# A change to a kernel

A Trainium2 kernel in raw Bass. Each change is traced through the code before it is run; then its result is given, and at the end why.

## The inputs

The reference program's inputs, by name, type and shape:

~~~text
x: float32 [100000, 128]
src: int32 [50000]
dst: int32 [50000]
edge_weight: float32 [50000]
L0_gnn_weight: float32 [128, 128]
L0_gnn_bias: float32 [128]
L1_gnn_W: float32 [8, 128, 128]
L1_gnn_b: float32 [8, 128]
L2_gnn_W_self: float32 [128, 128]
L2_gnn_b_self: float32 [128]
L2_gnn_W_nb: float32 [128, 128]
L2_gnn_b_nb: float32 [128]
L2_gnn_gamma: float32 [128]
L2_gnn_beta: float32 [128]
L3_gnn_W_self: float32 [128, 128]
L3_gnn_b_self: float32 [128]
L3_gnn_W_neigh: float32 [128, 128]
L3_gnn_b_neigh: float32 [128]
~~~

## The kernel

This version passes the check below. Parts that the changes do not touch are left out, as marked.

~~~python
from contextlib import ExitStack, contextmanager
import concourse.bass as bass
from concourse import mybir
F32 = mybir.dt.float32
I32 = mybir.dt.int32
BF16 = mybir.dt.bfloat16
F16 = mybir.dt.float16
ALU = mybir.AluOpType
ACT = mybir.ActivationFunctionType
AX = mybir.AxisListType
P = 128
D = 128
GROUP = 256
BLOCK = 512
PER = BLOCK // P
# ... lines 16 to 21 stand in the diff
class Dims:
    def __init__(self, n_nodes, n_edges):
        self.N, self.E = n_nodes, n_edges
        self.NB = -(-(n_nodes + GROUP) // (BLOCK * SLOTS)) * SLOTS
        self.NP = self.NB * BLOCK
        self.NG = self.NP // GROUP
        self.NC = -(-n_edges // (P * RING)) * RING
        self.EP = self.NC * P
        self.KEY_PAD = self.NP - GROUP
        self.RB = self.NC // 4
        self.SP = 125
# ... lines 33 to 38 left out
class Memory:
    def __init__(self, nc, ctx, d):
        def sb(name, shape, dt):
            return ctx.enter_context(nc.sbuf_tensor(name, shape, dt))
        self.bank = [ctx.enter_context(nc.psum_tensor(f"bank{i}", [P, 512], F32)) for i in range(8)]
        self.iota_free = sb("iota_free", [P, 512], F32)
        self.iota_half = sb("iota_half", [P, 1024], F16)
        self.iota_part = sb("iota_part", [P, 1], F32)
        self.group_base = sb("group_base", [P, d.NG], F32)
        self.ident = sb("ident", [P, P], F32)
        self.before = sb("before", [P, P], F16)
        self.ones_half = sb("ones_half", [P, P], F16)
# ... lines 51 to 60 left out
        self.w_alpha = sb("w_alpha", [P, d.NC], F32)
        self.w_mean = sb("w_mean", [P, d.NC], F32)
# ... lines 63 to 67 left out
        self.s_ev_parts = sb("s_ev_parts", [P, d.NC, 3], BF16)
        self.end_dst = sb("end_dst", [1, d.NG], I32)
        self.end_src = sb("end_src", [1, d.NG], I32)
        self.w0 = sb("w0", [P, D], F32)
        self.w1 = sb("w1", [P, D], F32)
        self.w2s = sb("w2s", [P, D], F32)
        self.w2n = sb("w2n", [P, D], F32)
        self.w3s = sb("w3s", [P, D], F32)
        self.w3n = sb("w3n", [P, D], F32)
        self.b0 = sb("b0", [3, PER * D], BF16)
        self.b1 = sb("b1", [3, D], F32)
        self.b2 = sb("b2", [3, PER * D], BF16)
        self.b3 = sb("b3", [3, PER * D], BF16)
        self.gamma = sb("gamma", [P, PER, D], F32)
        self.beta = sb("beta", [P, PER, D], F32)
# ... lines 83 to 135 left out
def phase_weights(nc, d, m, a):
    with ExitStack() as ctx:
        take = ctx.enter_context(semaphores(nc))
        def sb(name, shape, dt):
            return ctx.enter_context(nc.sbuf_tensor(name, shape, dt))
        rel = sb("rel", [P, N_REL, D], F32)
        rel_b = sb("rel_b", [3, N_REL, D], F32)
        bias = sb("bias", [3, 5, D], F32)
# ... lines 144 to 157 left out
        def _(sp):
# ... lines 159 to 161 left out
            for k in range(3):
                sp.dma_start(rel_b[k:k + 1, :, :], a["L1_gnn_b"].unsqueeze(0)).then_inc(loaded, 16)
                for i, name in enumerate(biases):
                    sp.dma_start(bias[k:k + 1, i, :], a[name].unsqueeze(0)).then_inc(loaded, 16)
# ... lines 166 to 196 left out
def phase_edges(nc, d, m, a):
    with ExitStack() as ctx:
        take = ctx.enter_context(semaphores(nc))
        names = ["src", "dst", "edge_weight"]
        rows = [ctx.enter_context(nc.sbuf_tensor(f"rows_{n}", [P, 4, P], F32 if n == "edge_weight" else I32))
# ... lines 202 to 220 left out
        def _(dve):
            nc.vector.memset(rows[0][:], d.KEY_PAD)
            nc.vector.memset(rows[1][:], d.KEY_PAD)
            nc.vector.memset(rows[2][:], 0.0).then_inc(filled, 1)
            dve.wait_ge(loaded, 16 * 3 * len(pieces))
            nc.vector.tensor_copy(rows_f[0][:], rows[0][:])
            nc.vector.tensor_copy(rows_f[1][:], rows[1][:]).then_inc(as_float, 1)
# ... lines 228 to 230 left out
            nc.vector.tensor_copy(m.ev[:], m.bank[2][:, 0:d.NC]).then_inc(copied, 1)
# ... lines 232 to 246 left out
def phase_segments(nc, d, m, a, weights_dram):
    SP, SW = d.SP, d.SW
    with ExitStack() as ctx:
        take = ctx.enter_context(semaphores(nc))
        def sb(name, shape, dt=F32):
            return ctx.enter_context(nc.sbuf_tensor(name, shape, dt))
        def sem(name):
            return take(name)
        dst_i, prev_i, next_i = (sb(n, [SP, SW], I32) for n in ("sg_dst", "sg_prev", "sg_next"))
        ev = sb("sg_ev", [SP, SW])
        same_prev, same_next, ends = sb("same_prev", [SP, SW]), sb("same_next", [SP, SW]), sb("seg_ends", [SP, SW])
# ... lines 258 to 260 left out
        alpha, mean, rsq = sb("sg_alpha", [SP, SW]), sb("sg_mean", [SP, SW]), sb("sg_rsq", [SP, SW])
# ... lines 262 to 266 left out
        filled, loaded, step = sem("sg_filled"), sem("sg_loaded"), sem("sg_step")
        col_ready, row_done, row_ready, col_done = sem("sg_col_ready"), sem("sg_row_done"), sem("sg_row_ready"), sem("sg_col_done")
        shifted, expd, rooted, stored = sem("sg_shifted"), sem("sg_exp"), sem("sg_rooted"), sem("sg_stored")
        w_ready, reloaded, turned = sem("sg_w_ready"), sem("sg_reloaded"), sem("sg_turned")
        deg_ready = sem("sg_deg_ready")
# ... lines 272 to 276 left out
        def _(sp):
# ... lines 278 to 286 left out
            for i, tile in enumerate((rsq, alpha, mean)):
                sp.dma_start(weights_dram[i, :].rearrange("(p w) -> p w", w=SW), tile[:]).then_inc(stored, 16)
            sp.wait_ge(stored, 48)
# ... lines 290 to 294 left out
        def _(dve):
# ... lines 296 to 302 left out
            nc.vector.tensor_tensor(same_prev[:], dst_i[:], prev_i[:], ALU.is_equal)
            link(nc.vector.tensor_tensor(same_next[:], dst_i[:], next_i[:], ALU.is_equal))
            nc.vector.tensor_scalar(ends[:], same_next[:], -1.0, 1.0, ALU.mult, ALU.add)
            nc.vector.tensor_scalar(reset[:], same_prev[:], -1.0, BIG, ALU.add, ALU.mult)
# ... lines 307 to 311 left out
            link(nc.vector.tensor_scalar(whole[0:1, 2, :], whole[0:1, 0, :], -1.0, BIG, ALU.add, ALU.mult))
            def scan(k, out, data0, data1, op0, op1, row0, start, backwards):
# ... lines 314 to 318 left out
                first = 0 if backwards else 1
                nc.vector.tensor_tensor_scan(turn(over[0:1, k, first:first + SP]), turn(row0),
# ... lines 321 to 325 left out
            def total(k, out, inclusive):
                link(nc.vector.tensor_tensor(inclusive[:], inclusive[:], ends[:], ALU.mult))
                scan(k, out, same_next, inclusive, ALU.mult, ALU.add, whole[0:1, 1, :], 0.0, True)
            scan(0, work, reset, ev, ALU.add, ALU.max, whole[0:1, 2, :], -BIG, False)
            total(1, top, work)
            nc.vector.tensor_tensor(ex[:], ev[:], top[:], ALU.subtract).then_inc(shifted, 1)
            scan(2, work, same_prev, ones, ALU.mult, ALU.add, whole[0:1, 0, :], 0.0, False)
            total(3, mean, work)
            link(nc.vector.tensor_copy(work2[:], mean[:]))
            nc.vector.engine_nop().then_inc(deg_ready, 1)
            link(nc.vector.reciprocal(mean[:], work2[:]))
            dve.wait_ge(expd, 1)
            scan(4, work, same_prev, alpha, ALU.mult, ALU.add, whole[0:1, 0, :], 0.0, False)
            total(5, top, work)
            link(nc.vector.reciprocal(top[:], top[:]))
            link(nc.vector.tensor_tensor(alpha[:], alpha[:], top[:], ALU.mult))
            dve.wait_ge(rooted, 1)
            link(nc.vector.reciprocal(rsq[:], rsq[:]))
# ... lines 344 to 351 stand in the diff
            nc.scalar.activation(alpha[:], ex[:], ACT.Exp).then_inc(expd, 1)
            act.wait_ge(deg_ready, 1)
            nc.scalar.activation(rsq[:], work2[:], ACT.Sqrt).then_inc(rooted, 1)
        @block.tensor
        def _(pe):
            pe.wait_ge(col_ready, 2)
            nc.tensor.transpose(row_ps[0:1, 0:SP], cols[:, 0:1], m.ident[0:SP, 0:SP])
            nc.tensor.transpose(row_ps[0:1, SP:2 * SP], cols[:, 1:2], m.ident[0:SP, 0:SP]).then_inc(row_done, 2)
            for k in range(6):
                backwards = k % 2
# ... lines 362 to 367 left out
            for i in range(3):
                for k in range(4):
                    last = nc.tensor.transpose(m.bank[2 + i][:, k * d.RB:(k + 1) * d.RB], wrows[0:d.RB, i, k, :],
                                               m.ident[0:d.RB, 0:d.RB])
            last.then_inc(turned, 1)
def phase_histogram(nc, d, m, norm_dram, sorts):
    with ExitStack() as ctx:
        take = ctx.enter_context(semaphores(nc))
        def sb(name, shape, dt):
            return ctx.enter_context(nc.sbuf_tensor(name, shape, dt))
        def sem(name):
            return take(name)
        U = RING
# ... lines 381 to 391 left out
        built, used, step = sem("hist_built"), sem("hist_used"), sem("hist_step")
        at_least_one, rooted, table_ready, stored = sem("hist_max"), sem("hist_root"), sem("hist_table"), sem("hist_stored")
        hist = m.bank[0:-(-d.KH // 4)]
# ... lines 395 to 398 left out
        def _(dve):
            link = chain(dve, step)
            with dve.Fori(0, d.NC // U) as i:
                for u in range(U):
                    c, s = i * U + u, u % 2
                    col = bass.ds(c, 1)
                    dve.wait_ge(used, c + 1)
                    nc.vector.tensor_scalar(oh_tile[:, s, :], m.iota_half[:, 0:d.TILES], sorts.src_tile[:, col], None, ALU.is_equal)
                    nc.vector.tensor_scalar(oh_node[:, s, :], m.iota_half[:, 0:P], sorts.src_node[:, col], None, ALU.is_equal)
                    nc.vector.tensor_scalar(oh_src[:, s, :], m.iota_half[:, 0:d.NG], sorts.src_group[:, col], None, ALU.is_equal)
                    nc.vector.tensor_scalar(oh_dst[:, s, :], m.iota_half[:, 0:d.NG], sorts.dst_group[:, col], None, ALU.is_equal).then_inc(built, 1)
# ... lines 410 to 414 left out
            for k in range(2):
                last = nc.vector.tensor_tensor_scan(incl[:, k, :], m.bank[2 + k][:, 0:d.NG], zeros[:], 0.0, ALU.add, ALU.add)
# ... lines 417 to 428 left out
            dve.wait_ge(rooted, 1)
            nc.vector.reciprocal(deg_r[:], deg_r[:]).then_inc(table_ready, 1)
        @block.scalar
        def _(act):
            act.wait_ge(at_least_one, 1)
            nc.scalar.activation(deg_r[:], deg[:], ACT.Sqrt).then_inc(rooted, 1)
        @block.tensor
        def _(pe):
# ... lines 437 to 439 left out
            def chunk(c, s, first, last_one):
# ... lines 441 to 446 left out
                nc.tensor.matmul(m.bank[3][:, 0:d.NG], m.ones[:], oh_dst[:, s, :], start=first, stop=last_one).then_inc(used, 1)
# ... lines 448 to 455 left out
        def _(sp):
            sp.wait_ge(table_ready, 1)
            sp.dma_start(norm_dram.rearrange("(k r l) o -> r k (l o)", k=d.KH, l=P), deg_r[:]).then_inc(stored, 16)
            sp.wait_ge(stored, 16)
class Sorts:
    def __init__(self, nc, ctx, d):
        def sb(name, shape, dt=F32):
            return ctx.enter_context(nc.sbuf_tensor(name, shape, dt))
# ... lines 464 to 491 left out
def phase_rank(nc, d, m, s, norm_dram):
    with ExitStack() as ctx:
        take = ctx.enter_context(semaphores(nc))
        def sb(name, shape, dt):
            return ctx.enter_context(nc.sbuf_tensor(name, shape, dt))
        def sem(name):
            return take(name)
        one_hot = sb("rank_hot", [P, 4, d.NG], F16)
# ... lines 500 to 503 left out
        hot_built, ranked, read = sem("rank_built"), sem("rank_ready"), sem("rank_read")
        index_staged = sem("norm_index_staged")
        past_wait = sem("norm_past_wait")
        gathered = [sem(f"norm_gathered{u}") for u in range(RING)]
        counted, copied, step = sem("rank_counted"), sem("norm_copied"), sem("rank_step")
        block = ctx.enter_context(nc.Block())
        @block.vector
        def _(dve):
            link = chain(dve, step)
            def build(c, slot):
                wait_from(dve, read, c - 3)
                nc.vector.tensor_scalar(one_hot[:, slot, :], m.iota_half[:, 0:d.NG], s.src_group[:, bass.ds(c, 1)], None,
                                        ALU.is_equal).then_inc(hot_built, 1)
            def count(c, slot):
                dve.wait_ge(hot_built, c + 1)
                wait_from(dve, counted, c)
                wait_from(dve, ranked, c - 2)
                nc.vector.tensor_tensor(s.earlier[:, (slot + 1) % 4, :], s.earlier[:, slot, :], one_hot[:, slot, :],
                                        ALU.add).then_inc(counted, 1)
            def extract(c, slot):
                dve.wait_ge(ranked, c + 1)
                wait_from(dve, read, c - 3)
                nc.vector.scalar_tensor_tensor(unused[:, slot, :], m.bank[slot][:, 0:d.NG], 1.0, one_hot[:, slot, :], ALU.mult, ALU.mult,
                                               accum_out=s.place[:, bass.ds(c, 1)]).then_inc(read, 1)
# ... lines 528 to 555 left out
            dve.wait_ge(copied, d.NC // RING)
            nc.vector.tensor_tensor(m.w_gcn[:], norm_out[:], m.w_in[:], ALU.mult)
        @block.tensor
        def _(pe):
            def chunk(c, slot):
                pe.wait_ge(hot_built, c + 1)
# ... lines 562 to 572 left out
        def _(pool):
            with pool.Fori(0, d.NC // RING) as i:
                nc.gpsimd.tensor_copy(index[:], m.row_src[:, bass.ds(i * RING, RING)]).then_inc(index_staged, 1)
                pool.wait_ge(index_staged, i + 1)
                pool.sem_inc(past_wait, 1)
                for u in range(RING):
                    nc.gpsimd.indirect_dma_start(
                        out=norms[:, u:u + 1], out_offset=None, in_=norm_dram,
                        in_offset=bass.IndirectOffsetOnAxis(ap=index[:, u:u + 1], axis=0)).then_inc(gathered[u], 16)
                for u in range(RING):
                    pool.wait_ge(gathered[u], (i + 1) * 16)
                nc.gpsimd.tensor_copy(norm_out[:, bass.ds(i * RING, RING)], norms[:]).then_inc(copied, 1)
                pool.wait_ge(copied, i + 1)
                pool.sem_inc(past_wait, 1)
def phase_scatter(nc, d, m, s, sorted_dram):
    with ExitStack() as ctx:
        take = ctx.enter_context(semaphores(nc))
        def sb(name, shape, dt):
            return ctx.enter_context(nc.sbuf_tensor(name, shape, dt))
        def sem(name):
            return take(name)
# ... lines 594 to 597 left out
        staged, past_wait = sem("record_staged"), sem("record_past_wait")
        scattered = [[sem(f"scattered{h}_{u}") for u in range(RING)] for h in range(2)]
        all_done, loaded, step = sem("scatter_done"), sem("sorted_loaded"), sem("sorted_step")
        block = ctx.enter_context(nc.Block())
        rounds = d.NC // RING
        @block.gpsimd
        def _(pool):
            def send(i, h, k):
                nc.gpsimd.tensor_copy(index[:, h, :], s.target[:, bass.ds(i * RING, RING)])
                nc.gpsimd.tensor_copy(sent[:, h, :, :], m.records[:, bass.ds(i * RING, RING), :]).then_inc(staged, 1)
                pool.wait_ge(staged, i + 1)
                pool.sem_inc(past_wait, 1)
                for u in range(RING):
                    nc.gpsimd.indirect_dma_start(
                        out=sorted_dram, out_offset=bass.IndirectOffsetOnAxis(ap=index[:, h, u:u + 1], axis=0),
                        in_=sent[:, h, u, :], in_offset=None).then_inc(scattered[h][u], 16)
            def landed(h, k):
                for u in range(RING):
# ... lines 616 to 634 left out
        def _(dve):
# ... lines 636 to 640 left out
            link(nc.vector.tensor_copy(m.s_ev_parts[:, :, 0], m.s_ev[:]))
            link(nc.vector.tensor_tensor(rest[:], m.s_ev[:], m.s_ev_parts[:, :, 0], ALU.subtract))
            link(nc.vector.tensor_copy(m.s_ev_parts[:, :, 1], rest[:]))
            link(nc.vector.tensor_tensor(m.s_ev_parts[:, :, 2], rest[:], m.s_ev_parts[:, :, 1], ALU.subtract))
GCN, REL, ATT, SAGE = "gcn", "rel", "att", "sage"
class At:
    def __init__(self, k, u, lag=0):
        self.k = k + (u - lag) // SLOTS
        self.u = (u - lag) % SLOTS
        self.b = self.k * SLOTS + self.u
        self.pair = self.u % 2
def over_blocks(engine, d, lags, body):
    def known(step):
        def at(lag):
            here = At(step // SLOTS, step % SLOTS, lag)
            return here if 0 <= here.b < d.NB else None
        body(at)
    for step in range(2 * SLOTS):
        known(step)
    with engine.Fori(2, d.NB // SLOTS - 1) as k:
        for u in range(SLOTS):
            body(lambda lag: At(k, u, lag))
    for step in range(d.NB - SLOTS, d.NB + lags):
        known(step)
def wait_from(engine, semaphore, value):
    if not isinstance(value, int) or value > 0:
# ... lines 667 to 675 stand in the diff
        def sb(name, shape, dt=F32):
            return ctx.enter_context(nc.sbuf_tensor(f"{kind}_{name}", shape, dt))
        def sem(name):
# ... lines 679 to 687 stand in the diff
        y = sb("y", [P, SLOTS, PER, D])
        out = sb("out", [P, SLOTS, PER, D])
        stats = sb("stats", [P, SLOTS, PER, 6])
# ... lines 691 to 696 stand in the diff
            own = sb("own", [P, SLOTS, PER, D])
            u_ = sb("u", [P, SLOTS, PER, D])
            t_ = sb("t", [P, SLOTS, PER, D])
            xb = sb("xb", [P, SLOTS, PER, D])
            agg_norm = sb("agg_norm", [P, SLOTS, PER])
            inv = sb("inv", [P, SLOTS, PER])
            moments_u = sb("moments_u", [P, SLOTS, PER, 2])
            mean_sq = sb("mean_sq", [P, SLOTS, PER])
            u_norm = sb("u_norm", [P, SLOTS, PER])
            s_ = sb("s", [P, SLOTS, PER])
            s_sq = sb("s_sq", [P, SLOTS, PER])
# ... lines 708 to 719 stand in the diff
        agg_summed, agg_copied = sem("agg_summed"), sem("agg_copied")
# ... lines 721 to 733 stand in the diff
        own_ps = m.bank[5:7]
        ev_ps = m.bank[6:8]
        norm_ps = m.bank[7]
        block = ctx.enter_context(nc.Block())
        def slot(c):
            return bass.ds(c % RING, 1)
        def part(c, k):
            return parts[:, bass.ds(c % RING * n_parts + k, 1), :].rearrange("p s f -> p (s f)")
        def flat(ap):
            return ap.rearrange("p j f -> p (j f)")
        @block.gpsimd
        def _(pool):
            pool.sem_inc(raw_free, RING)
            half = RING // 2
            def gather(i, h):
                nc.gpsimd.tensor_copy(index[:, h * half:(h + 1) * half],
                                      row[:, bass.ds(i * RING + h * half, half)]).then_inc(index_staged, 1)
                pool.wait_ge(index_staged, i * 2 + h + 1)
                for u in range(h * half, (h + 1) * half):
                    pool.wait_ge(raw_free, i * RING + u + 1)
                    pool.sem_inc(past_wait, 1)
                    nc.gpsimd.indirect_dma_start(
                        out=raw[:, u, :], out_offset=None, in_=x_in,
                        in_offset=bass.IndirectOffsetOnAxis(ap=index[:, u:u + 1], axis=0)).then_inc(gathered[u], 16)
            def pass_on(i, h):
                for u in range(h * half, (h + 1) * half):
# ... lines 760 to 764 left out
            with pool.Fori(1, d.NC // RING) as i:
# ... lines 766 to 769 left out
            pass_on(d.NC // RING - 1, 1)
        @block.sync
        def _(sp):
            def body(at):
                here = at(0)
                if here:
                    wait_from(sp, x_used, here.b - SLOTS + 1)
                    rows = x_in.shape[0]
                    if isinstance(here.b, int) and (here.b + 1) * BLOCK > rows:
                        p = (rows - here.b * BLOCK) // PER
                        sp.dma_start(flat(x[0:p, here.u, :, :]), x_in[here.b * BLOCK:rows, :].rearrange(
                            "(p j) f -> p (j f)", j=PER)).then_inc(x_loaded[here.u], 16)
                    else:
                        sp.dma_start(flat(x[:, here.u, :, :]), x_in[bass.ds(here.b * BLOCK, BLOCK), :].rearrange(
                            "(p j) f -> p (j f)", j=PER)).then_inc(x_loaded[here.u], 16)
                here = at(out_lag)
                if here:
                    sp.wait_ge(normed, here.b + 1)
                    if isinstance(here.b, int) and (here.b + 1) * BLOCK > rows_out:
                        p = (rows_out - here.b * BLOCK) // PER
                        sp.dma_start(x_out[here.b * BLOCK:rows_out, :].rearrange("(p j) f -> p (j f)", j=PER),
                                     flat(out[0:p, here.u, :, :])).then_inc(stored[here.u], 16)
                    else:
                        sp.dma_start(x_out[bass.ds(here.b * BLOCK, BLOCK), :].rearrange("(p j) f -> p (j f)", j=PER),
                                     flat(out[:, here.u, :, :])).then_inc(stored[here.u], 16)
            over_blocks(sp, d, out_lag, body)
            for u in range(SLOTS):
                sp.wait_ge(stored[u], 16 * (d.NB // SLOTS))
# ... lines 798 to 804 stand in the diff
                act.wait_ge(pairs_done, c + g + 1)
                nc.scalar.activation(part(c, 0), raw[:, slot(c), :].rearrange("p s f -> p (s f)"), ACT.Copy,
                                     scale=weight[:, bass.ds(c, 1)]).then_inc(hi_done, 1)
            high(0, 0)
# ... lines 809 to 820 stand in the diff
                    if transposed:
                        act.wait_ge(x_turned, here.b + 1)
                        wait_from(act, y_ready, here.b - 1)
                        nc.scalar.copy(xt[:, q, :], xt_ps[:]).then_inc(xt_copied, 1)
                    act.wait_ge(agg_summed, here.b + 1)
                    wait_from(act, y_ready, here.b - 1)
# ... lines 827 to 834 stand in the diff
                    wait_from(act, summed, here.b - SLOTS + 1)
                    nc.scalar.activation(agg_norm[:, here.u, :], norm_ps[:, 0:PER], ACT.Sqrt).then_inc(agg_rooted, 1)
                    nc.scalar.copy(flat(own[:, here.u, :, :]), own_ps[here.pair][:]).then_inc(own_copied, 1)
                here = at(4)
                if here and att:
                    act.wait_ge(var_ready, here.b + 1)
                    nc.scalar.activation(root_var[:, here.u, :], s_var[:, here.u, :], ACT.Sqrt, bias=m.eps_col[:]).then_inc(var_rooted, 1)
# ... lines 842 to 883 stand in the diff
                    dve.wait_ge(y_ready, here.b + 1)
                    dve.wait_ge(x_loaded[here.u], (here.k + 1) * 16)
                    if kind == ATT:
                        dve.wait_ge(agg_rooted, here.b + 1)
                        dve.wait_ge(own_copied, here.b + 1)
                        nc.vector.tensor_scalar(inv[:, here.u, :], agg_norm[:, here.u, :], NORM_EPS, None, ALU.add).then_inc(step, 1)
                        nc.vector.tensor_tensor(flat(xb[:, here.u, :, :]), flat(x[:, here.u, :, :]), flat(m.beta[:]), ALU.add).then_inc(x_used, 1)
                        dve.wait_ge(step, here.b * 5 + 1)
                        nc.vector.reciprocal(inv[:, here.u, :], inv[:, here.u, :]).then_inc(step, 1)
                        dve.wait_ge(step, here.b * 5 + 2)
                        for j in range(PER):
                            last = nc.vector.scalar_tensor_tensor(u_[:, here.u, j, :], y_ps[here.pair][:, j * D:(j + 1) * D],
                                                                  inv[:, here.u, j:j + 1], own[:, here.u, j, :], ALU.mult, ALU.add)
# ... lines 897 to 954 stand in the diff
                    else:
                        dve.wait_ge(summed, here.b + 1)
# ... lines 957 to 1006 stand in the diff
                    pe.wait_ge(pairs_done, pe.snap(chunk) + (here.b * 2 + 2 + RING))
                    pe.sem_inc(agg_summed, 1)
                    if transposed:
                        pe.wait_ge(x_loaded[here.u], (here.k + 1) * 16)
                        wait_from(pe, xt_copied, here.b)
                        for j in range(PER):
                            last = nc.tensor.transpose(xt_ps[:, j * P:(j + 1) * P], x[:, here.u, j, :], m.ident[:])
                        last.then_inc(x_turned, 1)
                here = at(1)
                if here:
                    q = here.pair
                    sums = y_ps[q]
                    pe.wait_ge(agg_copied, here.b + 1)
                    wait_from(pe, summed, here.b - 1)
                    aggT = [agg[:, q, j:BLOCK:PER] for j in range(PER)]
                    xT = [xt[:, q, j * P:(j + 1) * P] for j in range(PER)]
                    if kind == GCN or kind == SAGE:
                        nc.tensor.matmul(sums[:], m.ones[0:3, :], (m.b0 if kind == GCN else m.b3)[:], start=True, stop=False)
                    if att:
                        nc.tensor.matmul(own_ps[q][:], m.ones[0:3, :], m.b2[:], start=True, stop=False)
                    for j in range(PER):
                        window = slice(j * D, (j + 1) * D)
                        if kind == GCN:
                            last = nc.tensor.matmul(sums[:, window], aggT[j], m.w0[:], start=False, stop=j == PER - 1)
                        elif kind == REL:
                            nc.tensor.matmul(sums[:, window], ev_sum[:, q, j:BLOCK:PER], m.b1[:], start=True, stop=False)
                            last = nc.tensor.matmul(sums[:, window], aggT[j], m.w1[:], start=False, stop=True)
                        elif kind == SAGE:
# ... lines 1035 to 1039 left out
                    if att:
                        wait_from(pe, agg_rooted, here.b)
                        for j in range(PER):
                            last = nc.tensor.matmul(norm_ps[:, j:j + 1], square[:, q, j:BLOCK:PER], m.ones_col[:], start=True, stop=True)
                    last.then_inc(y_ready, 1)
            over_blocks(pe, d, 1, body)
# ... lines 1046 to 1048 left out
def program(nc, *args):
# ... lines 1050 to 1055 left out
    x1 = nc.dram_tensor("x1_scratch", [d.NP, D], F32).ap()
    x2 = nc.dram_tensor("x2_scratch", [d.NP, D], F32).ap()
    with ExitStack() as ctx:
# ... lines 1059 to 1071 left out
        phase_layer(nc, d, m, REL, x1, x2, d.NP, m.s_row, m.s_key, m.s_ev, m.end_src)
        phase_layer(nc, d, m, ATT, x2, x1, d.NP, *by_dst, m.w_alpha, m.end_dst)
# ... lines 1074 to 1088 left out
~~~

## The check

Each version is built for the chip and then run in the instruction-level simulator with its race detector on. The run must end, and the outputs must be finite and agree with the reference within bounds. A version can fail by a data race, a semaphore race, a deadlock, NaN or inf, wrong values, a read of memory that it has not written, or a refusal by the build. The simulator fills memory that was never written with NaN and refuses most reads of bytes that still belong to an earlier tile.

## Change 1, to the kernel above

~~~diff
--- before.py
+++ after.py
@@ -16,6 +16,7 @@
 RING = 8
 SLOTS = 4
 BIG = 1.0e30
+HALF_SCALE = 2048.0
 LN_EPS = 1e-5
 NORM_EPS = 1e-9
 N_REL = 8
@@ -344,8 +345,8 @@
             nc.vector.engine_nop().then_inc(w_ready, 1)
             dve.wait_ge(turned, 1)
             nc.vector.tensor_copy(m.w_in[:], m.bank[2][:, 0:d.NC])
-            nc.vector.tensor_copy(m.w_alpha[:], m.bank[3][:, 0:d.NC])
-            nc.vector.tensor_copy(m.w_mean[:], m.bank[4][:, 0:d.NC])
+            nc.vector.tensor_scalar(m.w_alpha[:], m.bank[3][:, 0:d.NC], HALF_SCALE, None, ALU.mult)
+            nc.vector.tensor_scalar(m.w_mean[:], m.bank[4][:, 0:d.NC], HALF_SCALE, None, ALU.mult)
         @block.scalar
         def _(act):
             act.wait_ge(shifted, 1)
@@ -667,9 +668,15 @@
         engine.wait_ge(semaphore, value)
 def phase_layer(nc, d, m, kind, x_in, x_out, rows_out, row, key, weight, ends):
     att, transposed = kind == ATT, kind in (ATT, SAGE)
-    n_parts = 4 if kind == REL else 3
+    n_sums = 2 if kind in (ATT, SAGE) else 3
+    part_type = F16 if n_sums == 2 else BF16
+    unscale = 1.0 / HALF_SCALE if n_sums == 2 else 1.0
+    n_parts = 4 if kind == REL else n_sums
     node_lag = 3 if att else 2
-    norm_lag = 5 if att else 3
+    stats_lag = 4 if att else 2
+    root_lag = stats_lag + 1
+    scale_lag = root_lag + 1
+    norm_lag = scale_lag + 1
     out_lag = norm_lag + 1
     with ExitStack() as ctx:
         take = ctx.enter_context(semaphores(nc))
@@ -679,9 +686,9 @@
             return take(f"{kind}_{name}")
         index = sb("index", [P, RING], I32)
         raw = sb("raw", [P, RING, D])
-        parts = sb("parts", [P, RING * n_parts, D], BF16)
-        resid = sb("resid", [P, RING, D])
-        hot = sb("hot", [P, RING, GROUP], BF16)
+        parts = sb("parts", [P, RING * n_parts, D], part_type)
+        resid = sb("resid", [P, RING, D]) if n_sums == 3 else None
+        hot = sb("hot", [P, RING, GROUP], part_type)
         x = sb("x", [P, SLOTS, PER, D])
         agg = sb("agg", [P, 2, BLOCK])
         xt = sb("xt", [P, 2, BLOCK])
@@ -691,6 +698,7 @@
         moments = sb("moments", [P, SLOTS, PER, 2])
         root = sb("root", [P, SLOTS, PER])
         scale = sb("scale", [P, SLOTS, PER])
+        shift = sb("shift", [P, SLOTS, PER])
         ev_sum = sb("ev_sum", [3, 2, BLOCK]) if kind == REL else None
         if att:
             square = sb("square", [P, 2, BLOCK])
@@ -708,12 +716,14 @@
             s_var = sb("s_var", [P, SLOTS, PER])
             root_var = sb("root_var", [P, SLOTS, PER])
             k_ = sb("k", [P, SLOTS, PER])
-            shift = sb("shift", [P, SLOTS, PER])
+            shift_u = sb("shift_u", [P, SLOTS, PER])
+            stats_u = sb("stats_u", [P, SLOTS, PER, 6])
         past_wait, past_dve_wait = sem("past_wait"), sem("past_dve_wait")
         index_staged = sem("index_staged")
         gathered = [sem(f"gathered{u}") for u in range(RING)]
         raw_ready, raw_free = sem("raw_ready"), sem("raw_free")
-        hi_done, mid_done, parts_ready = sem("hi_done"), sem("mid_done"), sem("parts_ready")
+        hi_done, mid_done = sem("hi_done"), sem("mid_done")
+        low_done = sem("low_done") if n_sums == 3 else None
         hot_built, pairs_done = sem("hot_built"), sem("pairs_done")
         x_loaded = [sem(f"x_loaded{u}") for u in range(SLOTS)]
         stored = [sem(f"stored{u}") for u in range(SLOTS)]
@@ -721,13 +731,13 @@
         x_turned, xt_copied = sem("x_turned"), sem("xt_copied")
         y_ready, summed = sem("y_ready"), sem("summed")
         x_used = sem("x_used") if att else summed
-        stats_done, moments_done, rooted, scaled, normed = (sem(n) for n in (
-            "stats_done", "moments_done", "rooted", "scaled", "normed"))
+        stats_done, moments_done, rooted, inverted, scaled, normed = (sem(n) for n in (
+            "stats_done", "moments_done", "rooted", "inverted", "scaled", "normed"))
         zeroed, step = sem("zeroed"), sem("step")
         if att:
             own_copied, agg_rooted, mean_ready, u_rooted = sem("own_copied"), sem("agg_rooted"), sem("mean_ready"), sem("u_rooted")
-            var_ready, var_rooted, k_ready, t_ready, t_scaled = (sem(n) for n in (
-                "var_ready", "var_rooted", "k_ready", "t_ready", "t_scaled"))
+            k_step, var_ready, var_rooted, k_ready, t_ready, t_scaled = (sem(n) for n in (
+                "k_step", "var_ready", "var_rooted", "k_ready", "t_ready", "t_scaled"))
         agg_ps = m.bank[0:2]
         y_ps = m.bank[2:4]
         xt_ps = m.bank[4]
@@ -798,7 +808,7 @@
         @block.scalar
         def _(act):
             chunk = act.alloc_register(f"{kind}_act_chunk")
-            end = act.alloc_register(f"{kind}_act_end")
+            end = [act.alloc_register(f"{kind}_act_end{i}") for i in range(2 * SLOTS)]
             act.reg_mov(chunk, 0)
             def high(c, g):
                 act.wait_ge(raw_ready, c + 1)
@@ -809,12 +819,12 @@
             def body(at):
                 here = at(0)
                 if here:
+                    if here.u == 0:
+                        act.reg_load(end, ends[0:1, bass.ds(here.b * 2, 2 * SLOTS)])
                     for h in range(2):
-                        g = here.b * 2 + h
-                        act.reg_load(end, ends[0:1, bass.ds(g, 1)])
-                        with act.While(lambda: act.snap(chunk) < act.snap(end)):
+                        with act.While(lambda: act.snap(chunk) < act.snap(end[here.u * 2 + h])):
                             act.reg_add(chunk, chunk, 1)
-                            high(act.snap(chunk), g)
+                            high(act.snap(chunk), here.b * 2 + h)
                 here = at(1)
                 if here:
                     q = here.pair
@@ -827,8 +837,8 @@
                     if kind == REL:
                         nc.scalar.copy(ev_sum[:, q, :], ev_ps[q][0:3, :])
                     if att:
-                        nc.scalar.activation(square[:, q, :], agg_ps[q][:], ACT.Square)
-                    nc.scalar.copy(agg[:, q, :], agg_ps[q][:]).then_inc(agg_copied, 1)
+                        nc.scalar.activation(square[:, q, :], agg_ps[q][:], ACT.Square, scale=unscale)
+                    nc.scalar.activation(agg[:, q, :], agg_ps[q][:], ACT.Copy, scale=unscale).then_inc(agg_copied, 1)
                 here = at(2)
                 if here and att:
                     act.wait_ge(y_ready, here.b + 1)
@@ -842,42 +852,62 @@
                     act.wait_ge(k_ready, here.b + 1)
                     for j in range(PER):
                         last = nc.scalar.activation(t_[:, here.u, j, :], u_[:, here.u, j, :], ACT.Identity,
-                                                    bias=shift[:, here.u, j:j + 1], scale=k_[:, here.u, j:j + 1])
+                                                    bias=shift_u[:, here.u, j:j + 1], scale=k_[:, here.u, j:j + 1])
                     last.then_inc(t_ready, 1)
                 here = at(3)
                 if here and att:
                     act.wait_ge(mean_ready, here.b + 1)
                     nc.scalar.activation(u_norm[:, here.u, :], mean_sq[:, here.u, :], ACT.Sqrt, scale=float(D)).then_inc(u_rooted, 1)
-                here = at(norm_lag - 1)
+                here = at(root_lag)
                 if here:
                     act.wait_ge(moments_done, here.b + 1)
                     nc.scalar.activation(root[:, here.u, :], moments[:, here.u, :, 1], ACT.Sqrt, bias=m.eps_col[:]).then_inc(rooted, 1)
-            over_blocks(act, d, norm_lag - 1, body)
+                here = at(norm_lag)
+                if here:
+                    act.wait_ge(scaled, here.b + 1)
+                    wait_from(act, stored[here.u], here.k * 16)
+                    for j in range(PER):
+                        last = nc.scalar.activation(out[:, here.u, j, :], y[:, here.u, j, :], ACT.Identity,
+                                                    bias=shift[:, here.u, j:j + 1], scale=scale[:, here.u, j:j + 1])
+                    last.then_inc(normed, 1)
+            over_blocks(act, d, norm_lag, body)
         @block.vector
         def _(dve):
             chunk = dve.alloc_register(f"{kind}_dve_chunk")
-            end = dve.alloc_register(f"{kind}_dve_end")
+            end = [dve.alloc_register(f"{kind}_dve_end{i}") for i in range(2 * SLOTS)]
             dve.reg_mov(chunk, 0)
             if kind == REL:
                 nc.vector.memset(parts[:, 3:RING * n_parts:n_parts, :], 0.0).then_inc(zeroed, 1)
                 dve.wait_ge(zeroed, 1)
-            def rest_of(c):
+            def low(c, between=lambda half: None):
+                rows = raw[:, slot(c), :].rearrange("p s f -> p (s f)")
+                dve.wait_ge(hi_done, c + 1)
+                if n_sums == 2:
+                    nc.vector.scalar_tensor_tensor(part(c, 1), rows, weight[:, bass.ds(c, 1)], part(c, 0), ALU.mult,
+                                                   ALU.subtract).then_inc(raw_free, 1)
+                    between(0)
+                    between(1)
+                    return
                 left = resid[:, slot(c), :].rearrange("p s f -> p (s f)")
-                dve.wait_ge(hi_done, c + 1)
-                nc.vector.scalar_tensor_tensor(left, raw[:, slot(c), :].rearrange("p s f -> p (s f)"), weight[:, bass.ds(c, 1)],
-                                               part(c, 0), ALU.mult, ALU.subtract).then_inc(raw_free, 1)
+                nc.vector.scalar_tensor_tensor(left, rows, weight[:, bass.ds(c, 1)], part(c, 0), ALU.mult,
+                                               ALU.subtract).then_inc(raw_free, 1)
+                if kind == REL:
+                    nc.vector.tensor_copy(part(c, 3)[:, 0:3], m.s_ev_parts[:, bass.ds(c, 1), :].rearrange("p c k -> p (c k)"))
+                between(0)
                 dve.wait_ge(raw_free, c + 1 + RING)
                 nc.vector.tensor_copy(part(c, 1), left).then_inc(mid_done, 1)
-                if kind == REL:
-                    nc.vector.tensor_copy(part(c, 3)[:, 0:3], m.s_ev_parts[:, bass.ds(c, 1), :].rearrange("p c k -> p (c k)"))
+                between(1)
                 dve.wait_ge(mid_done, c + 1)
-                nc.vector.tensor_tensor(part(c, 2), left, part(c, 1), ALU.subtract).then_inc(parts_ready, 1)
-            def one_hot(c, g):
+                nc.vector.tensor_tensor(part(c, 2), left, part(c, 1), ALU.subtract).then_inc(low_done, 1)
+            def one_hot(c, g, half):
+                to = slice(half * (GROUP // 2), (half + 1) * (GROUP // 2))
                 dve.wait_ge(pairs_done, c + g + 1)
-                nc.vector.tensor_scalar(hot[:, slot(c + g), :].rearrange("p s n -> p (s n)"), m.iota_half[:, 0:GROUP],
-                                        m.group_base[:, bass.ds(g, 1)], key[:, bass.ds(c, 1)], ALU.add,
-                                        ALU.is_equal).then_inc(hot_built, 1)
-            rest_of(0)
+                return nc.vector.tensor_scalar(hot[:, slot(c + g), to].rearrange("p s n -> p (s n)"), m.iota_half[:, to],
+                                               m.group_base[:, bass.ds(g, 1)], key[:, bass.ds(c, 1)], ALU.add, ALU.is_equal)
+            low(0)
+            def one_hots(c, g):
+                one_hot(c, g, 0)
+                one_hot(c, g, 1).then_inc(hot_built, 1)
             def body(at):
                 here = at(node_lag)
                 if here:
@@ -897,58 +927,68 @@
                         last.then_inc(summed, 1)
                         dve.wait_ge(summed, here.b + 1)
                         for j in range(PER):
-                            last = nc.vector.bn_stats(stats[:, here.u, j, :], u_[:, here.u, j, :])
+                            last = nc.vector.bn_stats(stats_u[:, here.u, j, :], u_[:, here.u, j, :])
                         last.then_inc(step, 1)
                         dve.wait_ge(step, here.b * 5 + 3)
                         dve.sem_inc(past_dve_wait, 1)
                         for j in range(PER):
-                            last = nc.vector.bn_aggr(moments_u[:, here.u, j, :], stats[:, here.u, j, :])
+                            last = nc.vector.bn_aggr(moments_u[:, here.u, j, :], stats_u[:, here.u, j, :])
                         last.then_inc(step, 1)
                         dve.wait_ge(step, here.b * 5 + 4)
                         mean, var = moments_u[:, here.u, :, 0], moments_u[:, here.u, :, 1]
                         nc.vector.tensor_tensor(mean_sq[:, here.u, :], mean, mean, ALU.mult).then_inc(step, 1)
                         dve.wait_ge(step, here.b * 5 + 5)
                         nc.vector.tensor_tensor(mean_sq[:, here.u, :], mean_sq[:, here.u, :], var, ALU.add).then_inc(mean_ready, 1)
-                    elif kind == SAGE:
+                    else:
+                        wait_from(dve, normed, here.b - SLOTS + 1)
+                    if kind == SAGE:
                         nc.vector.tensor_tensor(flat(y[:, here.u, :, :]), y_ps[here.pair][:], flat(x[:, here.u, :, :]),
                                                 ALU.add).then_inc(summed, 1)
-                    else:
+                    elif not att:
                         nc.vector.scalar_tensor_tensor(flat(y[:, here.u, :, :]), y_ps[here.pair][:], 0.0,
                                                        flat(x[:, here.u, :, :]), ALU.max, ALU.add).then_inc(summed, 1)
                 here = at(4)
                 if here and att:
                     mean, var = moments_u[:, here.u, :, 0], moments_u[:, here.u, :, 1]
                     dve.wait_ge(u_rooted, here.b + 1)
-                    nc.vector.tensor_scalar(s_[:, here.u, :], u_norm[:, here.u, :], 2.0 * NORM_EPS, None, ALU.add).then_inc(scaled, 1)
-                    dve.wait_ge(scaled, here.b * 5 + 1)
-                    nc.vector.reciprocal(s_[:, here.u, :], s_[:, here.u, :]).then_inc(scaled, 1)
-                    dve.wait_ge(scaled, here.b * 5 + 2)
-                    nc.vector.tensor_tensor(s_sq[:, here.u, :], s_[:, here.u, :], s_[:, here.u, :], ALU.mult).then_inc(scaled, 1)
-                    dve.wait_ge(scaled, here.b * 5 + 3)
+                    nc.vector.tensor_scalar(s_[:, here.u, :], u_norm[:, here.u, :], 2.0 * NORM_EPS, None, ALU.add).then_inc(k_step, 1)
+                    dve.wait_ge(k_step, here.b * 5 + 1)
+                    nc.vector.reciprocal(s_[:, here.u, :], s_[:, here.u, :]).then_inc(k_step, 1)
+                    dve.wait_ge(k_step, here.b * 5 + 2)
+                    nc.vector.tensor_tensor(s_sq[:, here.u, :], s_[:, here.u, :], s_[:, here.u, :], ALU.mult).then_inc(k_step, 1)
+                    dve.wait_ge(k_step, here.b * 5 + 3)
                     nc.vector.tensor_tensor(s_var[:, here.u, :], s_sq[:, here.u, :], var, ALU.mult).then_inc(var_ready, 1)
                 first = at(0)
                 if first:
+                    if first.u == 0:
+                        dve.reg_load(end, ends[0:1, bass.ds(first.b * 2, 2 * SLOTS)])
                     for h in range(2):
                         g = first.b * 2 + h
-                        dve.reg_load(end, ends[0:1, bass.ds(g, 1)])
-                        one_hot(dve.snap(chunk), g)
-                        with dve.While(lambda: dve.snap(chunk) < dve.snap(end)):
+                        one_hots(dve.snap(chunk), g)
+                        with dve.While(lambda: dve.snap(chunk) < dve.snap(end[first.u * 2 + h])):
                             dve.reg_add(chunk, chunk, 1)
                             c = dve.snap(chunk)
-                            rest_of(c)
-                            one_hot(c, g)
+                            def between(half):
+                                made = one_hot(c, g, half)
+                                if half:
+                                    made.then_inc(hot_built, 1)
+                            low(c, between)
                 if here and att:
                     dve.wait_ge(var_rooted, here.b + 1)
-                    nc.vector.reciprocal(k_[:, here.u, :], root_var[:, here.u, :]).then_inc(scaled, 1)
-                    dve.wait_ge(scaled, here.b * 5 + 4)
-                    nc.vector.tensor_tensor(k_[:, here.u, :], k_[:, here.u, :], s_[:, here.u, :], ALU.mult).then_inc(scaled, 1)
-                    dve.wait_ge(scaled, here.b * 5 + 5)
-                    nc.vector.scalar_tensor_tensor(shift[:, here.u, :], mean, -1.0, k_[:, here.u, :], ALU.mult, ALU.mult).then_inc(k_ready, 1)
+                    nc.vector.reciprocal(k_[:, here.u, :], root_var[:, here.u, :]).then_inc(k_step, 1)
+                    dve.wait_ge(k_step, here.b * 5 + 4)
+                    nc.vector.tensor_tensor(k_[:, here.u, :], k_[:, here.u, :], s_[:, here.u, :], ALU.mult).then_inc(k_step, 1)
+                    dve.wait_ge(k_step, here.b * 5 + 5)
+                    nc.vector.scalar_tensor_tensor(shift_u[:, here.u, :], mean, -1.0, k_[:, here.u, :], ALU.mult, ALU.mult).then_inc(k_ready, 1)
                     dve.wait_ge(t_ready, here.b + 1)
                     nc.vector.tensor_tensor(flat(t_[:, here.u, :, :]), flat(t_[:, here.u, :, :]), flat(m.gamma[:]), ALU.mult).then_inc(t_scaled, 1)
                     dve.wait_ge(t_scaled, here.b * 2 + 1)
+                    wait_from(dve, normed, here.b - SLOTS + 1)
                     nc.vector.tensor_tensor(flat(y[:, here.u, :, :]), flat(t_[:, here.u, :, :]), flat(xb[:, here.u, :, :]), ALU.add).then_inc(t_scaled, 1)
-                here = at(norm_lag - 1)
+                here, last_one = at(stats_lag), at(scale_lag)
+                if last_one:
+                    dve.wait_ge(rooted, last_one.b + 1)
+                    nc.vector.reciprocal(scale[:, last_one.u, :], root[:, last_one.u, :]).then_inc(inverted, 1)
                 if here:
                     if att:
                         dve.wait_ge(t_scaled, here.b * 2 + 2)
@@ -957,50 +997,49 @@
                     for j in range(PER):
                         last = nc.vector.bn_stats(stats[:, here.u, j, :], y[:, here.u, j, :])
                     last.then_inc(stats_done, 1)
+                if last_one:
+                    dve.wait_ge(inverted, last_one.b + 1)
+                    nc.vector.scalar_tensor_tensor(shift[:, last_one.u, :], moments[:, last_one.u, :, 0], -1.0,
+                                                   scale[:, last_one.u, :], ALU.mult, ALU.mult).then_inc(scaled, 1)
+                if here:
                     dve.wait_ge(stats_done, here.b + 1)
                     dve.sem_inc(past_dve_wait, 1)
                     for j in range(PER):
                         last = nc.vector.bn_aggr(moments[:, here.u, j, :], stats[:, here.u, j, :])
                     last.then_inc(moments_done, 1)
-                here = at(norm_lag)
-                if here:
-                    dve.wait_ge(rooted, here.b + 1)
-                    nc.vector.reciprocal(scale[:, here.u, :], root[:, here.u, :]).then_inc(zeroed, 1)
-                    wait_from(dve, stored[here.u], here.k * 16)
-                    dve.wait_ge(zeroed, here.b + 1 + (kind == REL))
-                    for j in range(PER):
-                        last = nc.vector.tensor_scalar(out[:, here.u, j, :], y[:, here.u, j, :], moments[:, here.u, j, 0:1],
-                                                       scale[:, here.u, j:j + 1], ALU.subtract, ALU.mult)
-                    last.then_inc(normed, 1)
-            over_blocks(dve, d, norm_lag, body)
+            over_blocks(dve, d, scale_lag, body)
         @block.tensor
         def _(pe):
             chunk = pe.alloc_register(f"{kind}_pe_chunk")
-            end = pe.alloc_register(f"{kind}_pe_end")
+            end = [pe.alloc_register(f"{kind}_pe_end{i}") for i in range(2 * SLOTS)]
             pe.reg_mov(chunk, 0)
             pe.sem_inc(pairs_done, RING)
             def pair(c, g, h, here, stop):
                 window = slice(h * GROUP, (h + 1) * GROUP)
                 one_hot = hot[:, slot(c + g), :].rearrange("p s n -> p (s n)")
                 pe.wait_ge(hot_built, c + g + 1)
-                pe.wait_ge(parts_ready, c + 1)
+                if n_sums == 3:
+                    pe.wait_ge(low_done, c + 1)
+                else:
+                    pe.wait_ge(raw_free, c + 1 + RING)
                 if kind == REL:
                     nc.tensor.matmul(ev_ps[here.pair][:, window], part(c, 3), one_hot, start=False, stop=stop)
-                for k in range(3):
+                for k in range(n_sums):
                     last = nc.tensor.matmul(agg_ps[here.pair][:, window], part(c, k), one_hot, start=False,
-                                            stop=stop and k == 2)
+                                            stop=stop and k == n_sums - 1)
                 last.then_inc(pairs_done, 1)
             def body(at):
                 here = at(0)
                 if here:
+                    if here.u == 0:
+                        pe.reg_load(end, ends[0:1, bass.ds(here.b * 2, 2 * SLOTS)])
                     wait_from(pe, agg_copied, here.b - 1)
                     for h in range(2):
                         g = here.b * 2 + h
-                        pe.reg_load(end, ends[0:1, bass.ds(g, 1)])
                         for sums in (agg_ps, ev_ps)[:1 + (kind == REL)]:
                             nc.tensor.matmul(sums[here.pair][:, h * GROUP:(h + 1) * GROUP], m.zeros[:, 0:P], m.zeros[:, 0:GROUP],
                                              start=True, stop=False)
-                        with pe.While(lambda: pe.snap(chunk) < pe.snap(end)):
+                        with pe.While(lambda: pe.snap(chunk) < pe.snap(end[here.u * 2 + h])):
                             pair(pe.snap(chunk), g, h, here, False)
                             pe.reg_add(chunk, chunk, 1)
                         pair(pe.snap(chunk), g, h, here, True)
~~~

### Trace

1. Hunks in order.
 - Constant `HALF_SCALE`.
 - `phase_segments`: `m.w_alpha` and `m.w_mean` are evacuated from banks 3 and 4 times 2048.
 - `phase_layer`: `n_sums` is 2 with F16 for ATT and SAGE, else 3 with BF16. Lags become 4/5/6/7/8 (stats, root, scale, norm, out) for ATT and 2/3/4/5/6 otherwise.
 - Buffers: `parts` and `hot` change dtype; `resid` becomes optional; `shift` serves all kinds; `shift_u` and `stats_u` are new.
 - Semaphores: `low_done` replaces `parts_ready`; `inverted` and `k_step` are new.
 - ACT: eight `end` registers, unscaling of `agg` and `square`, and the final normalisation into `out`.
 - DVE: `low`, half one-hots, `normed` waits, `shift` computation, `scaled` redefined.
 - PE: eight registers, a `raw_free` wait when `n_sums` is 2, two matmuls.

2. Scaling range. Could F16 overflow? ATT reads `x2`, a layer-norm output over 128 elements without gamma, so its magnitude is at most about sqrt(128) = 11.3. With alpha at most 1, 2048 * 11.3 is about 23200, below 65504. SAGE's call is left out; a mean weight is a reciprocal degree, also at most 1. High plus low F16 gives about 22 bits. The factor is removed in `agg` by `scale=unscale`, and in `square` before squaring, since an ACTIVATE applies the function to scale * in + bias (the Trainium skill, "ScalarE: Activation LUTs"). 1/2048 is exact. GCN and REL keep `unscale` 1.0 and their unscaled weights, so the values agree.

3. Parts. For `n_sums == 2`, DVE waits `hi_done >= c + 1`, writes `part(c, 1)` and increments `raw_free`. PE waits `raw_free >= c + 1 + RING`: for c = 0 that is 9, eight from the pool and one from DVE. Could other increments reach 9? DVE's c-th increment follows a gather that follows the pool's eight, and DVE increments once per chunk, so 9 needs chunk 0. High was seen through `hi_done` before low, so both parts are ordered for PE.
 Slot reuse: at c = 8, ACT's `high` waited `pairs_done >= 8 + g + 1`. With the initial 8, pairs through index g are complete, and chunk 0's last pair has an index at most g. DVE inherits this through `hi_done`.

4. REL and GCN. The copy to `part(c, 3)` now follows `hi_done` and precedes the final subtraction, whose `low_done` PE awaits. The subtraction also waits `mid_done`, incremented after that copy in DVE's FIFO stream. The initial zeroing is still awaited with `zeroed, 1`. With `zeroed` no longer incremented per block, the offset `(kind == REL)` also disappears; nothing printed still waits on that offset.

5. One-hots. `between(0)` writes columns 0..127 and `between(1)` 128..255 of `hot` slot (c + g) % 8; the second carries `hot_built`. Both wait `pairs_done >= c + g + 1`, already met by ACT before `hi_done`, so no new cycle. One increment still occurs per pair: one from `one_hots` per group and one per advanced chunk.

6. Register loads. At u = 0 the window starts at `b * 2` and has 8 columns: b = 0 gives 0..7, b = 8 gives 16..23, b = NB - 4 gives NG - 8..NG - 1, since NG = 2 NB. Indices `u * 2 + h` cover 0..7. The unrolled tail starts at NB - 4, u = 0, so it reloads. Does the builder accept a list, and eight registers per kind per engine? Four kinds make 36 named registers on each of three engines if none is released. The Trainium skill does not say how many exist; the printed lines show no refusal.

7. Is `y` overwritten before ACT reads it? REL writes block b in DVE step b + 2 after `wait_from(dve, normed, here.b - SLOTS + 1)`. For b = 4 the wait is 1, so block 0 was normalised. ACT does block 0 in step 5, needing `scaled` from DVE step 4; DVE waits in step 6. No cycle. ATT writes block 4 in step 8; block 0 is normalised in ACT step 7 with `scaled` from DVE step 6. In ACT step 7 the wait for `k_ready` concerns block 3, also DVE step 7. This closes too.

8. `scale` and `shift` reuse. In REL, block b's reciprocal is in step b + 4, whose node part handled b + 2 and waited `normed >= b - 1`, covering b - 4. At the tail, b = NB - 1 has no node part, but the last one, block NB - 1, waited `normed >= NB - 4`, covering NB - 5. ATT has the same distance through `at(4)`, which precedes the scale code in the body.

9. `root`, `moments`, `stats`. ACT writes `root` for block b after `moments_done >= b + 1`. In that DVE step `last_one` was b - 2 and `inverted >= b - 1` was awaited, so block b - 4's reciprocal is complete. `bn_aggr` of b overwrites moments of b - 4 after two later steps, with ACT's read covered by `rooted`. The reciprocal waits `rooted`; the shift waits `inverted`; ACT waits `scaled`. Each DVE read-after-write is covered by a semaphore wait; the skill page "VectorE: DVE Perf Modes" says that the DRAIN does not make one safe. ATT's first-stage statistics live in `stats_u`, with `step` waits in the same block, and `shift_u` is the name both its writer and reader use.

10. `out` reuse and first trips. ACT waits `stored[u] >= k * 16`: block 4 needs block 0's 16. For ATT, norm of block 4 is ACT step 11, SP stores block 0 in step 8. SP's load in step 8 waits `x_used >= 5`, block 4, DVE step 7. No cycle. In `Fori` step 8, `out_lag` 8 gives At(2, 0, 8): block 0, non-negative. Earlier steps never reach it, so no block is skipped or repeated. `k_step` counts five per block, matching its waits 1..5, while `scaled` now counts one.

11. Operands and space. Matmul pairs share F16 or BF16. ACT's new bias and scale are `[P, 1]` SBUF columns, and its writes go to SBUF. ATT loses 4096 bytes of `resid` and 2048 of `parts` against under 1 KiB of additions; REL gains 64 bytes.

12. Weighing. No ordering gap, range fault or missing writer appears. The riskiest new access is ACT's read of `y`, `scale` and `shift` while DVE moves on, closed by `wait_from(dve, normed, here.b - SLOTS + 1)`. The remaining doubt is the multi-register load and register count, which the printed lines do not decide. The forecast is a pass.

Verdict before the run: it passes the check (chance of passing: 77 in 100).

### Result

The version passed the check.

## Why change 1 passed

A near version failed with a data race:

~~~text
RaceCondition: Single-core race (core 0)
WRITE(gcn_y) without proper synchronization with prior op READ(gcn_y) which is Activation instruction #25, but this WRITE is only synchronized with Activation instructions through #23.
Prior Instruction I-2327 : ACT Activation wait:S[gcn_scaled]>=1 out=[dt.float32@gcn_out_set:[[2048, 128], [1, 128]]] in=[dt.float32@gcn_y_set:[[2048, 128], [1, 128]], dt.float32@gcn_shift_set:[[16, 128], [1, 1]], dt.float32@gcn_scale_set:[[16, 128], [1, 1]], 0] func=ActivationFunctionType.Identity 
[cut]
~~~

From that version to this one:

~~~diff
--- before.py
+++ after.py
@@ -940,8 +940,10 @@
                         dve.wait_ge(step, here.b * 5 + 5)
                         nc.vector.tensor_tensor(mean_sq[:, here.u, :], mean_sq[:, here.u, :], var, ALU.add).then_inc(mean_ready, 1)
-                    elif kind == SAGE:
+                    else:
+                        wait_from(dve, normed, here.b - SLOTS + 1)
+                    if kind == SAGE:
                         nc.vector.tensor_tensor(flat(y[:, here.u, :, :]), y_ps[here.pair][:], flat(x[:, here.u, :, :]),
                                                 ALU.add).then_inc(summed, 1)
-                    else:
+                    elif not att:
                         nc.vector.scalar_tensor_tensor(flat(y[:, here.u, :, :]), y_ps[here.pair][:], 0.0,
                                                        flat(x[:, here.u, :, :]), ALU.max, ALU.add).then_inc(summed, 1)
@@ -982,4 +984,5 @@
                     nc.vector.tensor_tensor(flat(t_[:, here.u, :, :]), flat(t_[:, here.u, :, :]), flat(m.gamma[:]), ALU.mult).then_inc(t_scaled, 1)
                     dve.wait_ge(t_scaled, here.b * 2 + 1)
+                    wait_from(dve, normed, here.b - SLOTS + 1)
                     nc.vector.tensor_tensor(flat(y[:, here.u, :, :]), flat(t_[:, here.u, :, :]), flat(xb[:, here.u, :, :]), ALU.add).then_inc(t_scaled, 1)
                 here, last_one = at(stats_lag), at(scale_lag)
~~~

The change moves the final normalisation from VectorE to ScalarE. In the old code VectorE wrote `y` and read it back with `tensor_scalar(out..., y...)`, so one engine did both, in queue order. Now ACT reads `y` under `wait_ge(scaled, here.b + 1)`, while DVE runs on and refills the same slot four blocks later. That is where it could most easily have broken.

The closing line is `wait_from(dve, normed, here.b - SLOTS + 1)`. For block 4 it asks for `normed` >= 1, so ACT has finished block 0. For GCN, DVE writes block 4 in step 6, and ACT normalises block 0 in step 5, using `scaled` from DVE step 4, so no cycle arises. ATT has the same wait before its own write of `y`.

The near version lacks exactly these two waits. Its message names a WRITE of `gcn_y` against the READ by I-2327, an Identity activation that waits `S[gcn_scaled]>=1`, hence block 0. The write was synchronised only through Activation #23, and the read is #25. The write is likely block 4's; the cut message does not show its block. The added `else:` branch serves GCN. An ATT race without its wait is not run.

The deciding rule, from the message and the code: a slot's new writer must wait until its reader has completed, here on the reader's completion semaphore `normed`.

On a chip. No chip run of this version is shown, and a pass in the simulator leaves that open.

The trace in hindsight. Step 7 decided it: it asked whether `y` is overwritten before ACT reads it and closed this with the `normed` wait, the very line the near version lacks. Recounted: REL block 4 waits for 1 in step 6 and ATT block 4 in step 8, against ACT steps 5 and 7. Steps 8 to 10 carry the same distance over to `scale`, `shift` and `out`, and their counts hold. Step 2 took SAGE's weight from a call that is left out, and step 6 left the list form of `reg_load` and the 36 registers per engine open. The pass settles that the build accepts both and that values stay within the check's bounds.

To carry over. When the last read of a rotating buffer moves to another engine, check that the writer of the slot's next use is ordered after that read, as here by a wait on that reader's completion semaphore, with the count for the block that held the slot before. Waits on the old engine's own instructions no longer cover it.
